# FFN up-projections: the 42-column tail of W2 packed into the last W1 chunk, with a new early handover from TensorE to VectorE

A Trainium2 kernel in raw Bass, reviewed for correctness before it was run.

## The reference

~~~python
import numpy as np
import jax
import jax.numpy as jnp
def _softmax(x, axis=-1):
    return jax.nn.softmax(x, axis=axis)
def _gelu(x):
    return jax.nn.gelu(x, approximate=True)
def _silu(x):
    return jax.nn.silu(x)
def _sigmoid(x):
    return jax.nn.sigmoid(x)
def _layernorm(x, axis=-1, eps=1e-05):
    m = jnp.mean(x, axis=axis, keepdims=True)
    v = jnp.var(x, axis=axis, keepdims=True)
    return (x - m) / jnp.sqrt(v + eps)
def _scatter_add(tgt, idx, src, axis=0):
    return tgt.at[idx].add(src)
def _segment_sum(src, seg, n):
    return jax.ops.segment_sum(src, seg, n)
kernel_name = 'mk_xattn_ffn_d1_seqx_r4_c22534'
def setup_inputs(seed: int=0):
    np.random.seed(seed)
    _w = jnp.asarray
    def _rec_inputs():
        import jax
        import jax.numpy as jnp
        _rk = jax.random.key(seed)
        x = -0.0002928 + 1 * jax.random.normal(jax.random.fold_in(_rk, 1), (8, 512, 256), jnp.float32)
        _lenS = 512 - jax.random.randint(jax.random.fold_in(_rk, 7), (8,), 0, max(1, 512 // 4) + 1, jnp.int32)
        _lenS2 = 1024 - jax.random.randint(jax.random.fold_in(_rk, 8), (8,), 0, max(1, 1024 // 4) + 1, jnp.int32)
        _ctx_1024P = jax.random.normal(jax.random.fold_in(_rk, 11), (8, 16, 256), jnp.float32)
        _ctx_1024c = jax.random.dirichlet(jax.random.fold_in(_rk, 511), 0.3 * jnp.ones((16,), jnp.float32), (8, 1024))
        _ctx_1024t = jnp.einsum('bsk,bkd->bsd', _ctx_1024c, _ctx_1024P)
        _ctx_1024t = _ctx_1024t * jax.lax.rsqrt(jnp.mean(jnp.square(_ctx_1024t)) + 1e-12) * 0.953939
        ctx_1024 = -1.39393e-06 + 0.999914 * (_ctx_1024t + 0.3 * jax.random.normal(jax.random.fold_in(_rk, 611), (8, 1024, 256), jnp.float32))
        _validS = jnp.arange(512)[None, :] < _lenS[:, None]
        _validS2 = jnp.arange(1024)[None, :] < _lenS2[:, None]
        _causal = jnp.tril(jnp.ones((512, 512), dtype=bool))
        mask_BxSxS2_bk0 = jnp.logical_not(jnp.broadcast_to(_validS2[:, None, :], (8, 512, 1024)))
        return (x, ctx_1024, mask_BxSxS2_bk0)
    x, ctx_1024, mask_BxSxS2_bk0 = _rec_inputs()
    def _L0_xattn_setup():
        import jax, jax.numpy as jnp
        import numpy as np
        D_MODEL = 256
        N_HEADS = 16
        HEAD_DIM = D_MODEL // N_HEADS
        BATCH = 2
        SEQ = 512
        key = jax.random.key(seed)
        ks = jax.random.split(key, 8)
        scale = 1.0 / np.sqrt(D_MODEL)
        q = jax.random.normal(ks[0], (BATCH, SEQ, D_MODEL), dtype=jnp.float32)
        k = jax.random.normal(ks[1], (BATCH, SEQ, D_MODEL), dtype=jnp.float32)
        v = jax.random.normal(ks[2], (BATCH, SEQ, D_MODEL), dtype=jnp.float32)
        mask = jax.random.bernoulli(ks[3], 0.1, (BATCH, SEQ, SEQ))
        w_q = jax.random.normal(ks[4], (D_MODEL, D_MODEL), dtype=jnp.float32) * scale
        w_k = jax.random.normal(ks[5], (D_MODEL, D_MODEL), dtype=jnp.float32) * scale
        w_v = jax.random.normal(ks[6], (D_MODEL, D_MODEL), dtype=jnp.float32) * scale
        w_o = jax.random.normal(ks[7], (D_MODEL, D_MODEL), dtype=jnp.float32) * scale
        return {'q': q, 'k': k, 'v': v, 'mask': mask, 'w_q': w_q, 'w_k': w_k, 'w_v': w_v, 'w_o': w_o}
    _L0_xattn_all = _L0_xattn_setup()
    _L0_xattn_in = {k: v for k, v in _L0_xattn_all.items() if k in ('w_q', 'w_k', 'w_v', 'w_o')}
    del _L0_xattn_all
    def _L0_ffn_setup():
        import math
        import jax, jax.numpy as jnp
        import numpy as np
        B, T, D = (4, 1024, 256)
        H = 16
        HD = D // H
        CAP = int(1024 * 0.125)
        DFF = int(D * 4 * 2 / 3)
        EPS = 1e-06
        def rmsnorm(x, g):
            return x * jax.lax.rsqrt(jnp.mean(x * x, axis=-1, keepdims=True) + EPS) * g
        key = jax.random.key(seed)
        ks = jax.random.split(key, 9)
        s = lambda k, shape: jax.random.normal(k, shape, jnp.float32) * 0.02
        return {'x': jax.random.normal(ks[0], (B, T, D), jnp.float32), 'w_router': s(ks[1], (D,)), 'W_qkv': s(ks[2], (3 * D, D)), 'W_out': s(ks[3], (D, D)), 'g1': jnp.ones((D,), jnp.float32), 'g2': jnp.ones((D,), jnp.float32), 'W1': s(ks[4], (DFF, D)), 'W2': s(ks[5], (DFF, D)), 'W3': s(ks[6], (D, DFF))}
    _L0_ffn_all = _L0_ffn_setup()
    _L0_ffn_in = {k: v for k, v in _L0_ffn_all.items() if k in ('w_router', 'W_qkv', 'W_out', 'g1', 'g2', 'W1', 'W2', 'W3')}
    del _L0_ffn_all
    return {'x': x, 'ctx_1024': ctx_1024, 'mask_BxSxS2_bk0': mask_BxSxS2_bk0, 'L0_xattn_w_q': _L0_xattn_in['w_q'], 'L0_xattn_w_k': _L0_xattn_in['w_k'], 'L0_xattn_w_v': _L0_xattn_in['w_v'], 'L0_xattn_w_o': _L0_xattn_in['w_o'], 'L0_ffn_w_router': _L0_ffn_in['w_router'], 'L0_ffn_W_qkv': _L0_ffn_in['W_qkv'], 'L0_ffn_W_out': _L0_ffn_in['W_out'], 'L0_ffn_g1': _L0_ffn_in['g1'], 'L0_ffn_g2': _L0_ffn_in['g2'], 'L0_ffn_W1': _L0_ffn_in['W1'], 'L0_ffn_W2': _L0_ffn_in['W2'], 'L0_ffn_W3': _L0_ffn_in['W3']}
def reference(x, ctx_1024, mask_BxSxS2_bk0, L0_xattn_w_q, L0_xattn_w_k, L0_xattn_w_v, L0_xattn_w_o, L0_ffn_w_router, L0_ffn_W_qkv, L0_ffn_W_out, L0_ffn_g1, L0_ffn_g2, L0_ffn_W1, L0_ffn_W2, L0_ffn_W3):
    import jax
    import jax.numpy as jnp
    def _L0_xattn_ref(q, k, v, mask, w_q, w_k, w_v, w_o):
        import jax, jax.numpy as jnp
        import numpy as np
        D_MODEL = 256
        N_HEADS = 16
        HEAD_DIM = D_MODEL // N_HEADS
        BATCH = 2
        SEQ = 512
        B, S, _ = q.shape
        def split_heads(x, w):
            y = x @ w.T
            return y.reshape(B, -1, N_HEADS, HEAD_DIM).transpose(0, 2, 1, 3)
        query = split_heads(q, w_q)
        key_ = split_heads(k, w_k)
        value = split_heads(v, w_v)
        scores = jnp.einsum('bhqd,bhkd->bhqk', query, key_) / np.sqrt(HEAD_DIM)
        scores = jnp.where(mask[:, None, :, :], jnp.float32(-1000000000.0), scores)
        attention = jax.nn.softmax(scores, axis=-1)
        out = jnp.einsum('bhqk,bhkd->bhqd', attention, value)
        out = out.transpose(0, 2, 1, 3).reshape(B, -1, N_HEADS * HEAD_DIM)
        return out @ w_o.T
    def _L0_ffn_ref(x, w_router, W_qkv, W_out, g1, g2, W1, W2, W3):
        import math
        import jax, jax.numpy as jnp
        import numpy as np
        B, T, D = (4, 1024, 256)
        H = 16
        HD = D // H
        CAP = int(1024 * 0.125)
        DFF = int(D * 4 * 2 / 3)
        EPS = 1e-06
        def rmsnorm(x, g):
            return x * jax.lax.rsqrt(jnp.mean(x * x, axis=-1, keepdims=True) + EPS) * g
        Bq, Tq, Dq = x.shape
        scores = x @ w_router
        _, idx = jax.lax.top_k(scores, CAP)
        x_sel = jnp.take_along_axis(x, idx[:, :, None], axis=1)
        h = rmsnorm(x_sel, g1)
        qkv = (h @ W_qkv.T).reshape(Bq, CAP, 3, H, HD)
        q, k, v = jnp.moveaxis(qkv, 2, 0)
        att = jnp.einsum('bqhd,bkhd->bhqk', q, k) / math.sqrt(HD)
        mask = jnp.triu(jnp.ones((CAP, CAP), bool), 1)
        att = jnp.where(mask, -jnp.inf, att)
        att = jax.nn.softmax(att, axis=-1)
        o = jnp.einsum('bhqk,bkhd->bqhd', att, v).reshape(Bq, CAP, Dq)
        x_attn = o @ W_out.T
        h2 = rmsnorm(x_sel + x_attn, g2)
        x_ff = jax.nn.silu(h2 @ W1.T) * (h2 @ W2.T) @ W3.T
        x_proc = x_sel + x_attn + x_ff
        out = x.at[jnp.arange(Bq)[:, None], idx].set(x_proc)
        return out
    x = x + _L0_xattn_ref(_layernorm(x, axis=-1), ctx_1024, ctx_1024, mask_BxSxS2_bk0, L0_xattn_w_q, L0_xattn_w_k, L0_xattn_w_v, L0_xattn_w_o)
    x = x + _L0_ffn_ref(_layernorm(x, axis=-1), L0_ffn_w_router, L0_ffn_W_qkv, L0_ffn_W_out, L0_ffn_g1, L0_ffn_g2, L0_ffn_W1, L0_ffn_W2, L0_ffn_W3)
    return x
_drawn_inputs = setup_inputs
def setup_inputs(seed=0):
    import zlib
    import numpy as np
    out = dict(_drawn_inputs(seed))
    spreads = {'L0_ffn_g1': (1.0, 0.6), 'L0_ffn_g2': (1.0, 0.6)}
    factors = {'L0_ffn_w_router': 4.586,
     'L0_ffn_W_qkv': 4.941,
     'L0_ffn_W_out': 4.664,
     'L0_ffn_W1': 8.0,
     'L0_ffn_W2': 8.0,
     'L0_ffn_W3': 8.0}
    for name, (base, spread) in spreads.items():
        noise = np.random.default_rng([zlib.crc32(name.encode()), seed]).standard_normal(out[name].shape)
        drawn = base * np.exp(spread * noise) if base else spread * noise
        out[name] = jnp.asarray(drawn.astype(out[name].dtype))
    for name, factor in factors.items():
        out[name] = (out[name] * factor).astype(out[name].dtype)
    return out
~~~

## The kernel before

This version passed the check below.

Parts that the change does not touch are left out, as marked.

~~~python
from contextlib import ExitStack
import concourse.bass as bass
from concourse import mybir
P = 128
B = 8
S = 512
SK = 1024
D = 256
H = 16
HD = D // H
HV = HD + 1
KC = D // P
QT = S // P
KT = SK // P
WORDS = SK // 4
M2 = 2
H8 = H // M2
G = 4
HG = H // G
STEPS = G * KT
N_PAIR = 3
CAP = 128
DFF = 682
FT = 6
BIG = 2.0 ** 30
DEN_LOW, DEN_HIGH = 2.0 ** -60, 2.0 ** 60
LN_EPS = 1e-5
RMS_EPS = 1e-6
F32 = mybir.dt.float32
BF16 = mybir.dt.bfloat16
U8 = mybir.dt.uint8
I32 = mybir.dt.int32
ALU = mybir.AluOpType
ACT = mybir.ActivationFunctionType
AX = mybir.AxisListType
MISC = 7
BANK_FIRST = {"xT0": 0, "xT1": 1, "K00": 2, "K01": 4, "Q0": 5, "valid": MISC}
BANK_LAST = {"wo": 0, "rows": 0, "spread": 4, "rank0": 4, "rank1": 4, "rank2": 4, "rank3": 4, "gather": 0, "hidT": 7, "k,q": 0, "v": 7, "pv": 7, "wout": 0,
             "hid2T": 1, "flag": 6, "u0": 7, "w0": 0, "u1": 1, "w1": 2, "down": 3}
FS_STEP = 17
PE_SLOT = [("P", "K00:1", 0, False), ("F", "wo0", 1, False), ("F", "wo1", 2, False), ("P", "V0", 3, True),
# ... lines 42 to 45 left out
           ("F", "pv", 20, False), ("P", "V3", 21, False), ("F", "wout", 22, False), ("P", "K10", 23, False), ("F", "hid2T", 24, False),
           ("F", "u0", 25, False), ("F", "w0", 26, False), ("F", "u1", 27, False), ("F", "w1", 28, False),
           ("F", "down:0", 29, False), ("F", "down:1", 30, False), ("X", "K00:0", 31, False)]
ACT_SLOT = [("P", "K00", 0), ("P", "K11", 5), ("F", "spread", 6), ("P", "xT0", 7), ("P", "xT1", 8), ("F", "hidT", 14),
            ("F", "v", FS_STEP), ("F", "fs", FS_STEP), ("P", "K01", 19), ("P", "differ", 21), ("P", "K10", 23), ("F", "hid2T", 24),
            ("F", "u0", 25), ("F", "u1", 27)]
DVE_ORDER = [("A", "norm3"), ("F", "wo0"), ("F", "wo1"), ("P", "V0"), ("F", "y"), ("P", "stats"), ("P", "xn"), ("F", "order0"),
             ("F", "order1"), ("N", "norm0"), ("F", "order2"), ("F", "order3"), ("P", "Q0"), ("P", "V1"), ("F", "selected"), ("P", "Q1"),
             ("F", "base"), ("F", "q"), ("N", "norm1a"), ("F", "k"), ("N", "norm1b"), ("P", "V2"), ("F", "pv"), ("P", "V3"), ("F", "wout"),
             ("N", "norm2"), ("F", "u0"), ("F", "w0"), ("F", "u1"), ("F", "w1"), ("F", "down")]
PE_SLOT_0 = [("I", "V0", 0, False), ("I", "V1", 1, False), ("I", "K10", 2, False),
             ("I", "V2", 3, False), ("I", "K11", 4, False), ("I", "V3", 5, False), ("I", "Q1", 6, False), ("P", "K00:0", 8, False),
# ... lines 58 to 67 left out
POOL_ORDER = [("F", "var"), ("P", "var"), ("F", "scatter"), ("F", "rms0"), ("F", "causal"), ("F", "rms1"), ("P", "differ"), ("F", "add")]
PE_FFN = ["wo", "spread", "gather", "hidT", "k,q", "v", "fs", "pv", "wout", "hid2T", "flag", "u0", "u1", "w0",
          "w1", "down:0", "down:1"]
ACT_FFN = ["rows", "hidT", "v", "fs", "hid2T", "u0", "u1"]
DVE_FFN = ["wo", "score", "rank0", "rank1", "rank2", "rank3", "gather", "check all", "k,q", "last base", "pv", "wout", "check", "u0", "u1", "w0", "w1",
           "down"]
POOL_FFN = ["root", "rms0", "causal", "rms1", "add"]
SPARE = { "spread": 13, "gather": 14, "hidT": 10, "pv": 14, "wout": 6, "hid2T": 10}
SPARE_FIRST = 18
SPARE_Q0 = 2
PE_FFN_MAX = ["wo0", "wo1", "spread", "gather", "hidT", "kq", "v", "sc0", "sc1", "sc2", "sc3", "pT0", "pT1", "pT2", "pT3",
              "pv", "wout", "hid2T", "u0", "w0", "u1", "w1", "down"]
ACT_FFN_MAX = ["spread", "hidT", "v", "exp0", "exp1", "pT0", "pT1", "pT2", "pT3", "hid2T", "u0", "u1"]
DVE_FFN_MAX = ["wo0", "wo1", "y", "rank0", "rank1", "rank2", "rank3", "gather", "base", "kq", "sc0", "sc1", "soft0", "sc2", "sc3", "soft1",
               "pv", "wout", "u0", "w0", "u1", "w1", "down"]
POOL_FFN_MAX = ["var", "rms0", "rms1", "add"]
def program(nc, io, out):
    with ExitStack() as top:
        sb = lambda name, shape, dt=F32: top.enter_context(nc.sbuf_tensor(name, shape, dt))
        sem = lambda name: top.enter_context(nc.semaphore(name))
        pair_bank = [top.enter_context(nc.psum_tensor(f"pair_bank{i}", [P, 2, 512], F32)) for i in range(N_PAIR)]
        o_bank = top.enter_context(nc.psum_tensor("o_bank", [P, 512], F32))
        m_bank = top.enter_context(nc.psum_tensor("m_bank", [P, 512], F32))
        bank = [pair_bank[i // 2][:, i % 2] for i in range(2 * N_PAIR)] + [o_bank[:], m_bank[:]]
        ident = sb("ident", [P, P])
        ones_col = sb("ones_col", [P, 1])
        iota_r = sb("iota_r", [P, CAP])
        before = sb("before", [P, QT, S], BF16)
        block_of = sb("block_of", [P, H8])
        parity = sb("parity", [P, 2])
        causal = sb("causal", [P, CAP])
        neg_half = sb("neg_half", [P, QT])
        wq, wk, wv = (sb(n, [P, KC, D]) for n in ("wq_sb", "wk_sb", "wv_sb"))
        wo = sb("wo", [P, KC, D])
        wqkv = sb("wqkv", [P, KC, 3 * D])
        wout = sb("wout", [P, KC, D])
        w1, w2 = (sb(n, [P, KC, FT * P]) for n in ("w1", "w2"))
        w3 = sb("w3", [P, FT, D])
        wr_b, g1_b, g2_b = (sb(n, [P, D]) for n in ("wr_b", "g1_b", "g2_b"))
        valid = sb("valid", [P, B, KT])
        all_valid = sb("all_valid", [P, KT])
        ctx_in = sb("ctx_in", [P, KC, SK])
        x_in = sb("x_in", [P, QT, D])
        mask_in = sb("mask_in", [P, QT, SK], U8)
        mask_words = mask_in[:].rearrange("p t k -> p (t k)").bitcast(I32)
        k_sb = [sb(f"k_sb{i}", [P, M2, SK]) for i in range(2)]
        q_sb = [sb(f"q_sb{i}", [P, M2, 2, S]) for i in range(2)]
        va = [sb(f"va{i}", [P, KT, H * HV + 16]) for i in range(2)]
        probs = [sb(f"probs{i}", [P, HG, S]) for i in range(2)]
# ... lines 117 to 119 left out
        xn = sb("xn", [P, QT, D])
        xn_t = sb("xn_t", [P, KC, S])
        o_blk = sb("o_blk", [P, S])
        o_nrm = sb("o_nrm", [P, S])
        o_t = sb("o_t", [P, KC, S])
        inv_all = sb("inv_all", [P, B * G, S // 32])
        x1 = sb("x1", [P, QT, D])
# ... lines 127 to 141 left out
        in_order = nc.dram_tensor("in_order", [CAP, D + 1], F32, kind="Internal").ap()
# ... lines 143 to 145 left out
        hid = sb("hid", [P, D])
        hid_t = sb("hid_t", [P, KC, CAP])
        hid2_t = sb("hid2_t", [P, KC, CAP])
        k_f = sb("k_f", [P, M2, CAP])
        q_f = sb("q_f", [P, M2, 2, CAP])
        v_s = sb("v_s", [P, H * HV + 16])
        p_f = sb("p_f", [P, HG, M2, 2, CAP])
        p_head = lambda h: p_f[:, h % H8 // 2, h // H8, h % 2]
        inv_f = sb("inv_f", [P, B, S // 32])
        f_nrm = sb("f_nrm", [P, KC, QT, 32])
        os_t = sb("os_t", [P, KC, CAP])
        att = sb("att", [P, D])
        half_tanh = [sb(f"half_tanh{r}", [P, 3 * P]) for r in range(2)]
        silu2 = [sb(f"silu2{r}", [P, 3 * P]) for r in range(2)]
        gate = sb("gate", [P, FT, P])
        differs = sb("differs", [P, B])
        checks = sb("checks", [P, 3])
        flags = sb("flags", [1, 3])
        flags_i = sb("flags_i", [1, 1], I32)
        w_in = {n: sem(f"{n}_in") for n in ("wk", "wv", "wq", "ffn_w", "rows", "ctx_half")}
        before_set, spare_done = sem("before_set"), sem("spare_done")
        consts, w_zero, w_perm, valid_ready, valid_t = (
            sem("consts"), sem("w_zero"), sem("w_perm"), sem("valid_ready"), sem("valid_t"))
        ctx_ready, ctx_free, x_ready, x_free = sem("ctx_ready"), sem("ctx_free"), sem("x_ready"), sem("x_free")
        mask_ready, mask_free, differ_ready = sem("mask_ready"), sem("mask_free"), sem("differ_ready")
        var_ready, rstd_ready, xn_ready, xT_sb = sem("var_ready"), sem("rstd_ready"), sem("xn_ready"), sem("xT_sb")
        k_sb_ready, v_sb_ready, q_sb_ready = sem("k_sb_ready"), sem("v_sb_ready"), sem("q_sb_ready")
        bank_free = [sem(f"bank_free{i}") for i in range(8)]
        done = {n: sem(f"{n}_done") for n in (
            "K", "V", "xT", "Q", "wo", "spread", "gather", "hidT", "kq", "v", "sc", "pT", "pv", "wout", "hid2T", "u",
            "w", "down", "flag")}
        s_ready, s_free = [sem(f"s_ready{i}") for i in range(N_PAIR)], [sem(f"s_free{i}") for i in range(N_PAIR)]
        o_ready, o_free, o_t_ready = sem("o_ready"), sem("o_free"), sem("o_t_ready")
        xres_in, x1_free = sem("xres_in"), sem("x1_free")
        var2_ready, rstd2_ready = sem("var2_ready"), sem("rstd2_ready")
        score_ready, all_ready, sel_ready, added, add_done = (
            sem("score_ready"), sem("all_ready"), sem("sel_ready"), sem("added"), sem("add_done"))
        rows_read, rows_copied = sem("rows_read"), sem("rows_copied")
        place_ready, rows_placed, xtok_in = sem("place_ready"), sem("rows_placed"), sem("xtok_in")
        ms_ready, rms_ready, hid_ready, hidT_sb = sem("ms_ready"), sem("rms_ready"), sem("hid_ready"), sem("hidT_sb")
        v_s_ready, kq_sb, pf_ready, pf_causal = sem("v_s_ready"), sem("kq_sb"), sem("pf_ready"), sem("pf_causal")
        os_ready, hid2_ready, hid2T_sb = sem("os_ready"), sem("hid2_ready"), sem("hid2T_sb")
        tanh_ready, tanh_free, gate_ready, delta_ready = (
            sem("tanh_ready"), sem("tanh_free"), sem("gate_ready"), sem("delta_ready"))
        base_ready, base_stored, checks_ready = sem("base_ready"), sem("base_stored"), sem("checks_ready")
        by_head = lambda t: t[:, 0:H * HV].rearrange("p (h c) -> p h c", c=HV)
        def load_ctx(sp, b):
            sp.wait_ge(ctx_free, 2)
            sp.sem_inc(ctx_free, -2)
            sp.dma_start(ctx_in[:], io["ctxT"][b].rearrange("(c p) k -> p c k", p=P)).then_inc(ctx_ready, 16)
        def load_x(sp, b):
            sp.wait_ge(x_free, 1)
            sp.sem_inc(x_free, -1)
            sp.dma_start(x_in[:], io["x"][b].rearrange("(t p) d -> p t d", p=P)).then_inc(x_ready, 16)
        def load_residual(sp, b):
            sp.wait_ge(x1_free, 1)
            sp.sem_inc(x1_free, -1)
            sp.dma_start(x1[:], io["x"][b].rearrange("(t p) d -> p t d", p=P)).then_inc(xres_in, 16)
        def load_mask(sp, b):
            sp.wait_ge(mask_free, 1)
            sp.sem_inc(mask_free, -1)
            sp.dma_start(mask_in[:], io["mask"][b].rearrange("(t p) k -> p t k", p=P)).then_inc(mask_ready, 16)
        def store(sp, b):
            sp.wait_ge(base_ready, 1)
# ... lines 210 to 219 left out
        def product(dst, pairs, begins=True, ends=True):
            for n, (a, c) in enumerate(pairs):
                for j in strips:
                    last = nc.tensor.matmul(dst[j], a[:, j], c, start=(begins and n == 0),
                                            stop=(ends and n == len(pairs) - 1))
            return last
        def share(part, n):
# ... lines 227 to 235 left out
        def pe_project(pe, stage, i, part=None):
            if stage[0] == "K":
                m, half = int(stage[1]), int(stage[2])
                if stage == "K00" and part != 1:
                    pe.wait_ge(ctx_ready, 16)
                    pe.sem_inc(ctx_ready, -16)
                dst = bank[i] if part == 1 else take_bank(pe, i)
                last = product(dst, [(wk[:, c, m * P:(m + 1) * P], ctx_in[:, c, half * 512:(half + 1) * 512])
                                     for c in share(part, KC)], part != 1, part != 0)
                if part != 0:
                    last.then_inc(done["K"], 1)
# ... lines 247 to 271 left out
        def pe_ffn(pe, stage, i, part=None):
# ... lines 273 to 306 left out
            elif stage == "hidT":
                pe.wait_ge(hid_ready, 1)
                pe.sem_inc(hid_ready, -1)
                dst = take_bank(pe, i)
                transposes(dst, [hid[:, c * P:(c + 1) * P] for c in range(KC)]).then_inc(done["hidT"], 1)
            elif stage in ("q", "k"):
                if stage == "q":
# ... lines 314 to 316 left out
                for n in range(2):
                    first = (D if stage == "k" else 0) + n * P
                    last = product(dst[:, n * CAP:(n + 1) * CAP], [(wqkv[:, c, first:first + P], hid_t[:, c]) for c in range(KC)])
                last.then_inc(done["kq"], 1)
            elif stage == "k,q":
                pe.wait_ge(hidT_sb, 1)
                pe.sem_inc(hidT_sb, -1)
                for e in range(2):
                    dst = take_bank(pe, i + e)
                    for n in range(2):
                        first = (D if e == 0 else 0) + n * P
                        last = product(dst[:, n * CAP:(n + 1) * CAP],
                                       [(wqkv[:, c, first:first + P], hid_t[:, c]) for c in range(KC)])
                    last.then_inc(done["kq"], 1)
            elif stage == "kq":
# ... lines 332 to 334 left out
                for n, first in enumerate((D, D + P, 0, P)):
                    last = product(dst[:, n * CAP:(n + 1) * CAP],
                                   [(wqkv[:, c, first:first + P], hid_t[:, c]) for c in range(KC)])
                last.then_inc(done["kq"], 1)
            elif stage == "v":
                dst = take_bank(pe, i)
                product(dst[:, 0:D], [(hid_t[:, c], wqkv[:, c, 2 * D:3 * D]) for c in range(KC)]).then_inc(done["v"], 1)
            elif stage == "pv":
                pe.wait_ge(pf_causal, 1)
# ... lines 344 to 359 left out
            elif stage == "hid2T":
                pe.wait_ge(hid2_ready, 1)
                pe.sem_inc(hid2_ready, -1)
                dst = take_bank(pe, i)
                transposes(dst, [x_res[:, c * P:(c + 1) * P] for c in range(KC)]).then_inc(done["hid2T"], 1)
            elif stage in ("u0", "u1", "w0", "w1"):
                r = int(stage[1])
                if stage == "u0":
                    pe.wait_ge(hid2T_sb, 1)
                    pe.sem_inc(hid2T_sb, -1)
                w = w1 if stage[0] == "u" else w2
                dst = take_bank(pe, i)
                for f in range(3):
                    last = product(dst[:, f * P:(f + 1) * P],
                                   [(w[:, c, (3 * r + f) * P:(3 * r + f + 1) * P], hid2_t[:, c]) for c in range(KC)])
                last.then_inc(done[stage[0]], 1)
            elif stage == "down":
                pe.wait_ge(gate_ready, 2 if part is None else 1)
                pe.sem_inc(gate_ready, -2 if part is None else -1)
                dst = bank[i] if part == 1 else take_bank(pe, i)
                last = product(dst[:, 0:D], [(gate[:, f], w3[:, f]) for f in share(part, FT)], part != 1, part != 0)
                if part != 0:
                    last.then_inc(done["down"], 1)
            elif stage == "flag":
                pe.wait_ge(o_free, 1)
                pe.wait_ge(checks_ready, 1)
                pe.sem_inc(checks_ready, -1)
                nc.tensor.matmul(bank[i][0:1, 0:3], ones_col[:], checks[:], start=True, stop=True).then_inc(done["flag"], 1)
# ... lines 388 to 393 left out
        def ring(b, s, e, after=0):
            n = STEPS * b + s + max(b - 1, 0) + (b > 0 and s > FS_STEP) + after
            return (2 * n + e) % N_PAIR
        def pe_ffn_scores(pe, b, s):
# ... lines 398 to 403 left out
            for m in range(M2):
                for r in range(HG):
                    rows = slice(32 * r, 32 * r + 32)
                    last = nc.tensor.matmul(pair_bank[pairs[r // 2]][:, r % 2, m * D:(m + 1) * D], k_f[rows, m], q_f[rows, m],
                                            start=True, stop=True)
                    if m == M2 - 1 and r % 2 == 1:
                        last.then_inc(s_ready[pairs[r // 2]], 1)
        def pe_scores(pe, b, s):
            fresh = {0: 1, KT // 2: 1, 2 * KT: 2}.get(s, 0) if b == 0 else {0: 4}.get(s, 0)
            if fresh:
                pe.wait_ge(k_sb_ready, fresh)
# ... lines 415 to 428 left out
        def pe_values(pe, b, s):
# ... lines 430 to 432 left out
            if t == 0:
                pe.wait_ge(o_free, 1)
                pe.sem_inc(o_free, -1)
            if g == 0 and t % 2 == 0:
                pe.wait_ge(v_sb_ready, 1)
                pe.sem_inc(v_sb_ready, -1)
# ... lines 439 to 472 left out
        def act_ffn(act, stage, i):
# ... lines 474 to 501 left out
            elif stage in ("u0", "u1"):
                r = int(stage[1])
                act.wait_ge(done["u"], 1)
                act.sem_inc(done["u"], -1)
                act.wait_ge(tanh_free, 1)
                act.sem_inc(tanh_free, -1)
                nc.scalar.activation(half_tanh[r][:], bank[i][:, 0:3 * P], ACT.Tanh, scale=0.5).then_inc(tanh_ready, 1)
        def act_ffn_scores(act, b, s):
            for e in range(2):
# ... lines 511 to 534 left out
        def dve_project(dve, stage, b, i, ok, general=False):
# ... lines 536 to 571 left out
            elif stage[0] == "Q":
                m = int(stage[1])
                dve.wait_ge(done["Q"], 1)
                dve.sem_inc(done["Q"], -1)
                nc.vector.tensor_scalar(q_sb[b % 2][:, m, 0], bank[i], parity[:, 0:1], None, ALU.mult).then_inc(q_sb_ready, 1)
                nc.vector.tensor_scalar(q_sb[b % 2][:, m, 1], bank[i], parity[:, 1:2], None, ALU.mult).then_inc(bank_free[i], 1)
                dve.drain().then_inc(q_sb_ready, 1)
        def square_sum(dve, src, col):
# ... lines 580 to 588 left out
        def dve_ffn(dve, stage, b, i):
# ... lines 590 to 666 left out
            elif stage in ("gather", "selected"):
# ... lines 668 to 683 left out
                nc.vector.scalar_tensor_tensor(out=hid[:], in0=x_sel, scalar=ms[:, 0:1], in1=g1_b[:],
                                               op0=ALU.mult, op1=ALU.mult).then_inc(hid_ready, 1)
            elif stage in ("base", "last base"):
                if stage == "last base":
# ... lines 688 to 691 left out
            elif stage == "q":
                dve.wait_ge(done["kq"], 1)
                dve.sem_inc(done["kq"], -1)
                for par in range(2):
                    last = nc.vector.tensor_scalar(q_f[:, :, par], bank[i][:, 0:D].rearrange("p (m k) -> p m k", m=M2),
                                                   parity[:, par:par + 1], None, ALU.mult)
                last.then_inc(bank_free[i], 1)
            elif stage == "k":
# ... lines 700 to 703 left out
            elif stage == "k,q":
# ... lines 705 to 709 left out
                for par in range(2):
                    last = nc.vector.tensor_scalar(q_f[:, :, par], bank[i + 1][:, 0:D].rearrange("p (m k) -> p m k", m=M2),
                                                   parity[:, par:par + 1], None, ALU.mult)
                last.then_inc(bank_free[i + 1], 1)
                dve.drain().then_inc(kq_sb, 1)
            elif stage == "kq":
# ... lines 716 to 718 left out
                for par in range(2):
                    last = nc.vector.tensor_scalar(q_f[:, :, par], bank[i][:, D:2 * D].rearrange("p (m k) -> p m k", m=M2),
                                                   parity[:, par:par + 1], None, ALU.mult)
                last.then_inc(bank_free[i], 1)
                dve.drain().then_inc(kq_sb, 1)
            elif stage == "pv":
# ... lines 725 to 732 left out
                for par in range(2):
                    nc.vector.tensor_tensor(f_nrm[:, :, :, par * HD:(par + 1) * HD], sums[:, :, par, :, 0:HD],
                                            inv[:, :, par].unsqueeze(3).broadcast_to([P, M2, QT, HD]), ALU.mult)
                dve.drain()
                nc.vector.transpose(os_t[:].rearrange("p m k -> p (m k)"), f_nrm[:].rearrange("p m c r -> p (m c r)")
                                    ).then_inc(os_ready, 1)
            elif stage == "wout":
                dve.wait_ge(done["wout"], 1)
                dve.sem_inc(done["wout"], -1)
                nc.vector.tensor_tensor(x_res[:], x_sel, bank[i][:, 0:D], ALU.add)
                dve.drain()
                square_sum(dve, x_res[:], 2)
                nc.vector.tensor_copy(att[:], bank[i][:, 0:D]).then_inc(bank_free[i], 1)
                dve.wait_ge(rms_ready, 1)
                dve.sem_inc(rms_ready, -1)
                nc.vector.scalar_tensor_tensor(out=x_res[:], in0=x_res[:], scalar=ms[:, 2:3], in1=g2_b[:],
                                               op0=ALU.mult, op1=ALU.mult).then_inc(hid2_ready, 1)
            elif stage in ("u0", "u1"):
                r = int(stage[1])
                dve.wait_ge(tanh_ready, 1)
                dve.sem_inc(tanh_ready, -1)
                nc.vector.scalar_tensor_tensor(out=silu2[r][:], in0=half_tanh[r][:], scalar=1.0, in1=bank[i][:, 0:3 * P],
                                               op0=ALU.add, op1=ALU.mult).then_inc(bank_free[i], 1)
                dve.drain().then_inc(tanh_free, 1)
            elif stage in ("w0", "w1"):
                r = int(stage[1])
                dve.wait_ge(done["w"], 1)
                dve.sem_inc(done["w"], -1)
                nc.vector.scalar_tensor_tensor(out=gate[:, 3 * r:3 * r + 3].rearrange("p f k -> p (f k)"), in0=bank[i][:, 0:3 * P],
                                               scalar=0.5, in1=silu2[r][:], op0=ALU.mult, op1=ALU.mult
                                               ).then_inc(bank_free[i], 1)
                dve.drain().then_inc(gate_ready, 1)
            elif stage == "check all":
                nc.vector.tensor_scalar(ties[0][:], inv_all[:].rearrange("p n c -> p (n c)"), DEN_LOW, None, ALU.is_ge)
                dve.drain()
                nc.vector.scalar_tensor_tensor(out=ties[0][:], in0=inv_all[:].rearrange("p n c -> p (n c)"), scalar=DEN_HIGH,
                                               in1=ties[0][:], op0=ALU.is_le, op1=ALU.mult, accum_out=checks[:, 0:1])
                dve.wait_ge(mask_free, 1)
                nc.vector.tensor_reduce(checks[:, 1:2], differs[:], op=ALU.add, axis=AX.X)
            elif stage == "check":
                nc.vector.tensor_scalar(ties[0][:, 0:B * S // 32], inv_f[:].rearrange("p b c -> p (b c)"), DEN_LOW, None,
                                        ALU.is_ge)
                dve.drain()
                nc.vector.scalar_tensor_tensor(out=ties[0][:, 0:B * S // 32], in0=inv_f[:].rearrange("p b c -> p (b c)"),
                                               scalar=DEN_HIGH, in1=ties[0][:, 0:B * S // 32], op0=ALU.is_le, op1=ALU.mult,
                                               accum_out=checks[:, 2:3])
                dve.drain().then_inc(checks_ready, 1)
            elif stage == "down":
                dve.wait_ge(done["down"], 1)
                dve.sem_inc(done["down"], -1)
                nc.vector.tensor_tensor(att[:], att[:], bank[i][:, 0:D], ALU.add).then_inc(bank_free[i], 1)
                dve.drain().then_inc(delta_ready, 1)
        def pool_project(pool, stage):
            if stage == "var":
# ... lines 787 to 799 left out
        def pool_ffn(pool, stage, n=None):
# ... lines 801 to 824 left out
            elif stage == "add":
                pool.wait_ge(base_stored, 16)
                pool.sem_inc(base_stored, -16)
                pool.wait_ge(delta_ready, 1)
                pool.sem_inc(delta_ready, -1)
                nc.gpsimd.indirect_dma_start(out.rearrange("b s d -> (b s) d"), bass.IndirectOffsetOnAxis(row_of[:, 0:1], 0),
                                             att[:], None, compute_op=ALU.add).then_inc(added, 16)
# ... lines 832 to 834 left out
            elif stage in ("rms0", "rms1"):
                col = 2 * int(stage[3])
                pool.wait_ge(ms_ready, 1)
                pool.sem_inc(ms_ready, -1)
                nc.gpsimd.tensor_scalar(ms[:, col + 1:col + 2], ms[:, col:col + 1], 1.0 / D, RMS_EPS, ALU.mult, ALU.add)
                pool.drain()
                nc.gpsimd.tensor_tensor(ms[:, col:col + 1], ms[:, col + 1:col + 2], neg_half[:, 0:1], ALU.pow
# ... lines 842 to 845 left out
        with ExitStack() as ctx:
            own = lambda name, shape, dt=F32: ctx.enter_context(nc.sbuf_tensor(name, shape, dt))
# ... lines 848 to 853 left out
            def _(sp):
                def load_mask_and_row(b):
                    load_mask(sp, b)
                    sp.dma_start(mask_row[:], io["mask"][b, 0].partition_broadcast(P)).then_inc(mask_ready, 16)
                load_x(sp, 0)
                for w, n, s in ((w_perm_in[0], "wkT", "wk"), (w_perm_in[1], "wqT", "wq")):
                    sp.dma_start(w, io[n].rearrange("(c p) n -> p c n", p=P)).then_inc(w_in[s], 16)
                sp.wait_ge(ctx_free, 2)
                sp.sem_inc(ctx_free, -2)
                for e, ready in enumerate((ctx_ready, w_in["ctx_half"])):
                    keys = slice(e * 512, (e + 1) * 512)
                    sp.dma_start(ctx_in[:, :, keys], io["ctxT"][0].rearrange("(c p) k -> p c k", p=P)[:, :, keys]
                                 ).then_inc(ready, 16)
                sp.dma_start(wv[:], io["wvT"].rearrange("(c p) n -> p c n", p=P)).then_inc(w_in["wv"], 16)
                for b in range(B):
                    sp.dma_start(rows_u8[b * KT:(b + 1) * KT], io["mask"][b, 0].rearrange("(t p) -> t p", p=P)
                                 ).then_inc(w_in["rows"], 16)
                load_residual(sp, 0)
                load_x(sp, 1)
                load_mask_and_row(0)
                load_ctx(sp, 1)
                sp.wait_ge(w_zero, 1)
                sp.sem_inc(w_zero, -1)
                sp.dma_start(wo[:], io["woT"].rearrange("(c p) n -> p c n", p=P)).then_inc(w_in["ffn_w"], 16)
                sp.dma_start(wqkv[:], io["wqkvT"].rearrange("(c p) n -> p c n", p=P)).then_inc(w_in["ffn_w"], 16)
                sp.dma_start(wout[:], io["woutT"].rearrange("(c p) n -> p c n", p=P)).then_inc(w_in["ffn_w"], 16)
                sp.dma_start(w1[:, :, 0:DFF], io["w1T"].rearrange("(c p) n -> p c n", p=P)).then_inc(w_in["ffn_w"], 16)
                sp.dma_start(w2[:, :, 0:DFF], io["w2T"].rearrange("(c p) n -> p c n", p=P)).then_inc(w_in["ffn_w"], 16)
                full = DFF // P
                sp.dma_start(w3[:, 0:full], io["w3T"][0:full * P].rearrange("(c p) n -> p c n", p=P)
                             ).then_inc(w_in["ffn_w"], 16)
                sp.dma_start(w3[0:DFF - full * P, full], io["w3T"][full * P:DFF]).then_inc(w_in["ffn_w"], 16)
                for dst, name in ((wr_b, "w_router"), (g1_b, "g1"), (g2_b, "g2")):
                    sp.dma_start(dst[:], io[name].partition_broadcast(P)).then_inc(w_in["ffn_w"], 16)
                for b in range(B):
                    if b + 2 < B:
                        load_x(sp, b + 2)
                    if b > 0:
                        load_selected(sp, b - 1)
                        load_residual(sp, b)
                        store(sp, b - 1)
                    if b + 1 < B:
                        load_mask_and_row(b + 1)
                    if b + 2 < B:
                        load_ctx(sp, b + 2)
                store(sp, B - 1)
            N_FFN_W = 10
            @block.gpsimd
            def _(pool):
                nc.gpsimd.memset(before[:], 1.0).then_inc(before_set, 1)
                nc.gpsimd.memset(ident[:], 0.0)
                nc.gpsimd.memset(neg_half[:], -0.5)
                nc.gpsimd.memset(causal[:], 0.0)
                nc.gpsimd.memset(block_of[:], 1.0)
                nc.gpsimd.memset(ones_col[:], 1.0)
                nc.gpsimd.memset(all_valid[:], 1.0)
                nc.gpsimd.memset(va[0][:, :, H * HV:], 1.0)
                pool.drain()
                nc.gpsimd.affine_select(out=ident[:], in_=ident[:], compare_op=ALU.not_equal, fill=1.0, base=0,
                                        pattern=[[-1, P]], channel_multiplier=1)
                nc.gpsimd.affine_select(out=block_of[:], in_=block_of[:], compare_op=ALU.is_ge, fill=0.0,
                                        base=0, pattern=[[-HD, H8]], channel_multiplier=1)
                pool.drain()
                nc.gpsimd.affine_select(out=block_of[:], in_=block_of[:], compare_op=ALU.is_gt, fill=0.0,
                                        base=HD, pattern=[[HD, H8]], channel_multiplier=-1)
                pool.drain().then_inc(consts, 1)
                pool_project(pool, "var")
                nc.gpsimd.memset(w1[:, :, DFF:], 0.0)
                nc.gpsimd.memset(w2[:, :, DFF:], 0.0)
                nc.gpsimd.memset(w3[:, DFF // P], 0.0)
                pool.drain().then_inc(w_zero, 1)
                nc.gpsimd.memset(va[1][:, :, H * HV:], 1.0)
                nc.gpsimd.memset(v_s[:], 1.0)
                nc.gpsimd.iota(y_tok[:, :, D], pattern=[[P, QT]], base=0, channel_multiplier=1,
                               allow_small_or_imprecise_dtypes=True)
                nc.gpsimd.iota(iota_r[:], pattern=[[1, CAP]], base=0, channel_multiplier=0,
                               allow_small_or_imprecise_dtypes=True)
                pool.wait_ge(spare_done, 1)
                for t in range(QT):
                    nc.gpsimd.affine_select(out=before[:, t], in_=before[:, t], compare_op=ALU.is_gt, fill=0.0,
                                            base=t * P, pattern=[[-1, S]], channel_multiplier=1)
# ... lines 935 to 947 left out
            def _(act):
                for n, (w, s) in enumerate(((wk, "wk"), (wq, "wq"))):
                    act.wait_ge(w_in[s], 16)
                    for c in range(KC):
                        nc.scalar.activation(w[:, c].rearrange("p (m h d) -> p m h d", m=M2, h=H8),
                                             w_perm_in[n][:, c].rearrange("p (m d h) -> p m h d", m=M2, h=H8), ACT.Copy)
# ... lines 954 to 956 left out
                for b in range(B):
                    todo = slots(b, ACT_SLOT if b > 0 else ACT_SLOT_0)
                    for s in range(STEPS):
                        act_scores(act, b, s)
                        for stage, at, kind in todo:
                            if at == s and kind in ("P", "I", "X"):
                                act_project(act, stage, b if stage == "differ" else b + {"I": 0, "P": 1, "X": 2}[kind], MISC)
                            elif at == s and stage == "fs":
                                act_ffn_scores(act, b, s)
                            elif at == s:
# ... lines 967 to 974 left out
            def _(dve):
# ... lines 976 to 988 left out
                dve_project(dve, "xn", 0, MISC, None)
                dve.wait_ge(w_in["rows"], 16 * B)
                nc.vector.tensor_scalar(rows[:], rows_u8[:], -1.0, 1.0, ALU.mult, ALU.add).then_inc(valid_ready, 1)
                dve.wait_ge(valid_t, 1)
                nc.vector.tensor_copy(valid[:].rearrange("p b t -> p (b t)"), bank[BANK_FIRST["valid"]][:, 0:B * KT]
# ... lines 994 to 996 left out
                for b in range(B):
                    if b == 1:
                        dve.wait_ge(consts, 2)
                        dve.wait_ge(w_in["ffn_w"], 16 * N_FFN_W)
                    for stage, kind in slots(b, DVE_ORDER if b > 0 else DVE_ORDER_0):
                        dve.drain()
# ... lines 1003 to 1027 left out
            def _(pe):
# ... lines 1029 to 1041 left out
                pe_project(pe, "xT1", BANK_FIRST["xT1"])
                pe.wait_ge(w_in["ctx_half"], 16)
                pe_project(pe, "K01", BANK_FIRST["K01"], 0)
                valid_keys()
# ... lines 1046 to 1048 left out
                spare_products(SPARE_Q0, o_bank[:]).then_inc(spare_done, 1)
                pe.wait_ge(w_in["wv"], 16)
                for i in range(4):
                    pe.wait_ge(bank_free[i], 1)
                for b in range(B):
                    todo = slots(b, PE_SLOT if b > 0 else PE_SLOT_0)
                    if b == 1:
                        pe.wait_ge(w_in["ffn_w"], 16 * N_FFN_W)
                    for s in range(STEPS):
                        if b == 0 and s == 1:
# ... lines 1059 to 1090 left out
        with ExitStack() as ctx:
            own = lambda name, shape, dt=F32: ctx.enter_context(nc.sbuf_tensor(name, shape, dt))
# ... lines 1093 to 1099 left out
            gsem = lambda name: top.enter_context(nc.semaphore(name))
# ... lines 1101 to 1326 left out
def kernel(**inputs):
# ... lines 1328 to 1353 left out
    io = {n: nc.dram_tensor(f"in_{n}", v.shape, mybir.dt.from_np(v.dtype), kind="ExternalInput").ap()
          for n, v in arrays.items()}
    out = nc.dram_tensor("out_dram", (B, S, D), mybir.dt.float32, kind="ExternalOutput").ap()
# ... lines 1357 to 1360 left out
~~~

## The change

DFF is 682, so the sixth 128-column chunk of W1 and of W2 holds only 42 real columns each. The change stores W2's last 42 columns in the unused part of W1's last chunk, at column offset 64. One product in stage `u1` then yields both tails, and stage `w1` drops from three chunk products to two. TensorE computes the shared chunk first and signals `rest_done`, so VectorE can lift the W2 tail into `w_rest`, scaled by 0.5, while the other two `u1` chunks are still being computed. The last gate chunk is formed on 42 partitions, over rows that are zeroed once.

~~~diff
--- before.py
+++ after.py
@@ -21,8 +21,10 @@
 N_PAIR = 3
 CAP = 128
 DFF = 682
 FT = 6
+REST = DFF - (FT - 1) * P
+W2_REST = 64
 BIG = 2.0 ** 30
 DEN_LOW, DEN_HIGH = 2.0 ** -60, 2.0 ** 60
 LN_EPS = 1e-5
 RMS_EPS = 1e-6
@@ -100,9 +102,9 @@
         wq, wk, wv = (sb(n, [P, KC, D]) for n in ("wq_sb", "wk_sb", "wv_sb"))
         wo = sb("wo", [P, KC, D])
         wqkv = sb("wqkv", [P, KC, 3 * D])
         wout = sb("wout", [P, KC, D])
-        w1, w2 = (sb(n, [P, KC, FT * P]) for n in ("w1", "w2"))
+        w1, w2 = sb("w1", [P, KC, FT * P]), sb("w2", [P, KC, (FT - 1) * P])
         w3 = sb("w3", [P, FT, D])
         wr_b, g1_b, g2_b = (sb(n, [P, D]) for n in ("wr_b", "g1_b", "g2_b"))
         valid = sb("valid", [P, B, KT])
         all_valid = sb("all_valid", [P, KT])
@@ -156,8 +158,9 @@
         os_t = sb("os_t", [P, KC, CAP])
         att = sb("att", [P, D])
         half_tanh = [sb(f"half_tanh{r}", [P, 3 * P]) for r in range(2)]
         silu2 = [sb(f"silu2{r}", [P, 3 * P]) for r in range(2)]
+        w_rest = sb("w_rest", [REST, P])
         gate = sb("gate", [P, FT, P])
         differs = sb("differs", [P, B])
         checks = sb("checks", [P, 3])
         flags = sb("flags", [1, 3])
@@ -184,10 +187,10 @@
         place_ready, rows_placed, xtok_in = sem("place_ready"), sem("rows_placed"), sem("xtok_in")
         ms_ready, rms_ready, hid_ready, hidT_sb = sem("ms_ready"), sem("rms_ready"), sem("hid_ready"), sem("hidT_sb")
         v_s_ready, kq_sb, pf_ready, pf_causal = sem("v_s_ready"), sem("kq_sb"), sem("pf_ready"), sem("pf_causal")
         os_ready, hid2_ready, hid2T_sb = sem("os_ready"), sem("hid2_ready"), sem("hid2T_sb")
-        tanh_ready, tanh_free, gate_ready, delta_ready = (
-            sem("tanh_ready"), sem("tanh_free"), sem("gate_ready"), sem("delta_ready"))
+        rest_done, tanh_ready, tanh_free, gate_ready, delta_ready = (
+            sem("rest_done"), sem("tanh_ready"), sem("tanh_free"), sem("gate_ready"), sem("delta_ready"))
         base_ready, base_stored, checks_ready = sem("base_ready"), sem("base_stored"), sem("checks_ready")
         by_head = lambda t: t[:, 0:H * HV].rearrange("p (h c) -> p h c", c=HV)
         def load_ctx(sp, b):
             sp.wait_ge(ctx_free, 2)
@@ -368,11 +371,13 @@
                     pe.wait_ge(hid2T_sb, 1)
                     pe.sem_inc(hid2T_sb, -1)
                 w = w1 if stage[0] == "u" else w2
                 dst = take_bank(pe, i)
-                for f in range(3):
+                for f in {"u1": (2, 0, 1), "w1": (0, 1)}.get(stage, (0, 1, 2)):
                     last = product(dst[:, f * P:(f + 1) * P],
                                    [(w[:, c, (3 * r + f) * P:(3 * r + f + 1) * P], hid2_t[:, c]) for c in range(KC)])
+                    if stage == "u1" and f == 2:
+                        last.then_inc(rest_done, 1)
                 last.then_inc(done[stage[0]], 1)
             elif stage == "down":
                 pe.wait_ge(gate_ready, 2 if part is None else 1)
                 pe.sem_inc(gate_ready, -2 if part is None else -1)
@@ -748,19 +753,27 @@
                 nc.vector.scalar_tensor_tensor(out=x_res[:], in0=x_res[:], scalar=ms[:, 2:3], in1=g2_b[:],
                                                op0=ALU.mult, op1=ALU.mult).then_inc(hid2_ready, 1)
             elif stage in ("u0", "u1"):
                 r = int(stage[1])
+                if r == 1:
+                    dve.wait_ge(rest_done, 1)
+                    dve.sem_inc(rest_done, -1)
+                    nc.vector.tensor_scalar(w_rest[:], bank[i][W2_REST:W2_REST + REST, 2 * P:3 * P], 0.5, None, ALU.mult)
                 dve.wait_ge(tanh_ready, 1)
                 dve.sem_inc(tanh_ready, -1)
                 nc.vector.scalar_tensor_tensor(out=silu2[r][:], in0=half_tanh[r][:], scalar=1.0, in1=bank[i][:, 0:3 * P],
                                                op0=ALU.add, op1=ALU.mult).then_inc(bank_free[i], 1)
                 dve.drain().then_inc(tanh_free, 1)
             elif stage in ("w0", "w1"):
                 r = int(stage[1])
+                if r == 1:
+                    nc.vector.tensor_tensor(gate[0:REST, FT - 1], w_rest[:], silu2[r][0:REST, 2 * P:3 * P], ALU.mult)
                 dve.wait_ge(done["w"], 1)
                 dve.sem_inc(done["w"], -1)
-                nc.vector.scalar_tensor_tensor(out=gate[:, 3 * r:3 * r + 3].rearrange("p f k -> p (f k)"), in0=bank[i][:, 0:3 * P],
-                                               scalar=0.5, in1=silu2[r][:], op0=ALU.mult, op1=ALU.mult
+                n = 3 - r
+                nc.vector.scalar_tensor_tensor(out=gate[:, 3 * r:3 * r + n].rearrange("p f k -> p (f k)"),
+                                               in0=bank[i][:, 0:n * P], scalar=0.5, in1=silu2[r][:, 0:n * P],
+                                               op0=ALU.mult, op1=ALU.mult
                                                ).then_inc(bank_free[i], 1)
                 dve.drain().then_inc(gate_ready, 1)
             elif stage == "check all":
                 nc.vector.tensor_scalar(ties[0][:], inv_all[:].rearrange("p n c -> p (n c)"), DEN_LOW, None, ALU.is_ge)
@@ -877,9 +890,12 @@
                 sp.dma_start(wo[:], io["woT"].rearrange("(c p) n -> p c n", p=P)).then_inc(w_in["ffn_w"], 16)
                 sp.dma_start(wqkv[:], io["wqkvT"].rearrange("(c p) n -> p c n", p=P)).then_inc(w_in["ffn_w"], 16)
                 sp.dma_start(wout[:], io["woutT"].rearrange("(c p) n -> p c n", p=P)).then_inc(w_in["ffn_w"], 16)
                 sp.dma_start(w1[:, :, 0:DFF], io["w1T"].rearrange("(c p) n -> p c n", p=P)).then_inc(w_in["ffn_w"], 16)
-                sp.dma_start(w2[:, :, 0:DFF], io["w2T"].rearrange("(c p) n -> p c n", p=P)).then_inc(w_in["ffn_w"], 16)
+                w2_in = io["w2T"].rearrange("(c p) n -> p c n", p=P)
+                whole = (FT - 1) * P
+                sp.dma_start(w2[:], w2_in[:, :, 0:whole]).then_inc(w_in["ffn_w"], 16)
+                sp.dma_start(w1[:, :, whole + W2_REST:whole + W2_REST + REST], w2_in[:, :, whole:DFF]).then_inc(w_in["ffn_w"], 16)
                 full = DFF // P
                 sp.dma_start(w3[:, 0:full], io["w3T"][0:full * P].rearrange("(c p) n -> p c n", p=P)
                              ).then_inc(w_in["ffn_w"], 16)
                 sp.dma_start(w3[0:DFF - full * P, full], io["w3T"][full * P:DFF]).then_inc(w_in["ffn_w"], 16)
@@ -896,9 +912,9 @@
                         load_mask_and_row(b + 1)
                     if b + 2 < B:
                         load_ctx(sp, b + 2)
                 store(sp, B - 1)
-            N_FFN_W = 10
+            N_FFN_W = 11
             @block.gpsimd
             def _(pool):
                 nc.gpsimd.memset(before[:], 1.0).then_inc(before_set, 1)
                 nc.gpsimd.memset(ident[:], 0.0)
@@ -918,9 +934,9 @@
                                         base=HD, pattern=[[HD, H8]], channel_multiplier=-1)
                 pool.drain().then_inc(consts, 1)
                 pool_project(pool, "var")
                 nc.gpsimd.memset(w1[:, :, DFF:], 0.0)
-                nc.gpsimd.memset(w2[:, :, DFF:], 0.0)
+                nc.gpsimd.memset(gate[:, FT - 1], 0.0)
                 nc.gpsimd.memset(w3[:, DFF // P], 0.0)
                 pool.drain().then_inc(w_zero, 1)
                 nc.gpsimd.memset(va[1][:, :, H * HV:], 1.0)
                 nc.gpsimd.memset(v_s[:], 1.0)
~~~

## The check

The check is the build for the chip, then a run in the instruction-level simulator with its race detector on. The run must end, and the outputs must be finite and agree with the reference within bounds. The ways it can end:

A. it passes
B. a data race: two accesses to the same memory (SBUF, PSUM or DRAM) that nothing orders, a PSUM bank conflict among them
C. a semaphore race: a wait that different increments can meet, or an increment or clear that is not ordered with a wait and can change what the wait sees
D. deadlock or hang: instructions wait on each other for ever, whether the build finds the cycle, the simulator stops, or the run times out
E. NaN or inf turns up in an output or on the way
F. wrong values: finite, but they differ from the reference by more than the check allows
G. a read of memory that was never written or still holds another tile's data, or an access out of bounds
H. the build refuses the kernel: no space, an operand or instruction that the hardware rules do not allow, or a check of the builder such as low-precision accumulation
I. the chip stops the program with an error

## The review, before the run

**PSUM bank of `u1` (least trust).** TensorE now runs the chunks as `"u1": (2, 0, 1)`. It raises `rest_done` after chunk 2, then writes columns 0:256 of the same `dst` with chunks 0 and 1.

VectorE waits only on `rest_done`. It then reads `bank[i][W2_REST:W2_REST + REST, 2 * P:3 * P]`, which is partitions 64–105, columns 256–383. Three chunks of 128 fp32 columns take 1536 bytes, so all three lie in one 2 KiB bank. Chunks 0 and 1 write all 128 partitions, including quadrants 2 and 3, which VectorE is reading.

The bytes are disjoint, but the bank and the quadrants are shared. The Trainium skill (PSUM — Partial Sum Buffer) says that TensorE writing and VectorE reading one bank × quadrant collide even at disjoint columns. It adds that the hardware raises an error rather than arbitrating.

Nothing orders the read against the two later products. `done["u"]` comes after them, but VectorE reaches it only through `tanh_ready`, which it waits on after the read. At KC = 2, at least four matmuls follow the signal, so the overlap is the intended case.

There is a second unordered pair on this bank. ScalarE's Tanh reads `bank[i][:, 0:3 * P]` after `done["u"]`, and nothing makes it wait for the `w_rest` read. Before the change, every access to this bank was handed over whole: PE, then ACT by `done["u"]`, then DVE by `tanh_ready`, then `bank_free`.

**Bank reuse.** `bank_free` still comes from the later `silu2` instruction on the same queue, so PE's next use follows the `w_rest` read. Safe.

**`rest_done` counts.** There is one increment per `u1` and one wait with a decrement of 1 per DVE `u1`. The next increment lies a batch later, behind DVE work. The `u1`, `w1` order holds in all the visible stage lists. Safe, and no cycle appears.

**Layout.** REST = 682 − 640 = 42. W2's tail goes to w1 columns 704–745 and W1's own data ends at 681, so they are disjoint. Chunk 5 covers 640–767, which puts the W2 tail on output partitions 64–105. Start 64 with 42 partitions is a legal quadrant start. `w2` is 640 wide, and stage `w1` reads at most column (3+1+1)·128 = 640. Safe.

**Zeroing and DMA.** Pool clears `w1[:, :, DFF:]` and `gate[:, FT - 1]`, drains and raises `w_zero`. SP waits for that before both w1 loads. DVE and PE wait for `ffn_w` at b = 1, which also orders the gate memset before its first write. The loads are wo, wqkv, wout, w1, w2, the w1 tail, two of w3 and three broadcasts. That is 11, which matches `N_FFN_W = 11`.

**`w_rest` and `silu2`.** The `dve.drain()` ending `u1` separates their writes from the tensor_tensor in `w1`. Both inputs of that instruction start at partition 0.

**`gate`.** Columns 3:5 come from the bank and chunk 5 rows 0–41 from `w_rest`. Rows 42–127 stay zero and meet zero rows of `w3`. The write now precedes the wait on `done["w"]`, but DVE passed the previous batch's `done["down"]` earlier, so PE has finished reading. `gate_ready` follows a drain after both writes.

**Numerics.** The gate is still 0.5·w·(1 + tanh(u/2))·u. The extra Tanh values on partitions 64–105 are finite and never used. The later `start` flags clear only written-bits, so chunk 2's data survives, as it did for earlier chunks in the old order.

**Space.** `w2` shrinks by 1024 bytes per partition and `w_rest` takes 512. Safe.

The remaining doubt is whether the detector judges PSUM by bank or by byte. By byte, everything is ordered and the kernel would pass.

A 0.31, B 0.60, C 0.02, D 0.01, E 0.01, F 0.01, G 0.01, H 0.02, I 0.01.

Forecast: B.

## The result

The version failed with a data race.

~~~text
PsumBankConflict: PSUM bank conflict (core 0): DVE READ(m_bank) and the earlier PE WRITE(m_bank) both use PSUM bank 7, partitions 64-95, and nothing orders them: the earlier instruction is PE instruction #1280 and engine DVE is only synchronized with PE instructions through #1265. Two engines may not access one 2048-byte PSUM bank within the same 32-partition quadrant at the same time, reads included and whether or not their bytes overlap (here partitions 64-95 on PE and 64-105 on DVE): the bank is one single-ported RAM per partition and the hardware does not arbitrate. On trn2 the NEFF runs to completion and NRT reports TRAINIUM_NC_ERROR_TYPE_PSUM_COLLISION (NRT_EXEC_COMPLETED_WITH_ERR, code 1004), a colliding read can return corrupted data and a colliding Activation or DVE write is mostly dropped; measured for every pairing of a PE write, an Activation read or write and a DVE read or write in one block, clean across quadrants and across banks. Order the two with a semaphore wait, or put them on different banks. (neuron-cc's scheduler fences such pairs, in a pass concourse does not run; Tile serializes the accesses to each PSUM bank.)
Prior Instruction I-6500 :  PE Matmult out=[dt.float32@m_bank_set+32896:[[512, 32], [1, 128]]] in=[dt.float32@hid2_t_set+128:[[256, 128], [1, 128]], dt.float32@w1_set+1344:[[1536, 128], [1, 32]]] start_tensor_calc=False stop_tensor_calc=True tile_size=(128, 32) tile_position=(0, 64) 
Current Instruction I-3177 : DVE TensorScalarPtr out=[dt.float32@w_rest_set:[[128, 42], [1, 128]]] in=[dt.float32@m_bank_set+33024:[[512, 42], [1, 128]], 0.5] op0=AluOpType.mult reverse0=False op1=AluOpType.bypass reverse1=False apply_transpose=False is_tensor_scalar_addr=False is_scalar_tensor_tensor=False is_tensor_tensor_scan=False negate_second_output=False 
~~~

## The repair

A later version passed the same check. Against the failing version:

~~~diff
--- before.py
+++ after.py
@@ -182,20 +182,20 @@
         xres_in, x1_free = sem("xres_in"), sem("x1_free")
         var2_ready, rstd2_ready = sem("var2_ready"), sem("rstd2_ready")
         score_ready, all_ready, sel_ready, added, add_done = (
             sem("score_ready"), sem("all_ready"), sem("sel_ready"), sem("added"), sem("add_done"))
         rows_read, rows_copied = sem("rows_read"), sem("rows_copied")
         place_ready, rows_placed, xtok_in = sem("place_ready"), sem("rows_placed"), sem("xtok_in")
         ms_ready, rms_ready, hid_ready, hidT_sb = sem("ms_ready"), sem("rms_ready"), sem("hid_ready"), sem("hidT_sb")
         v_s_ready, kq_sb, pf_ready, pf_causal = sem("v_s_ready"), sem("kq_sb"), sem("pf_ready"), sem("pf_causal")
         os_ready, hid2_ready, hid2T_sb = sem("os_ready"), sem("hid2_ready"), sem("hid2T_sb")
-        rest_done, tanh_ready, tanh_free, gate_ready, delta_ready = (
-            sem("rest_done"), sem("tanh_ready"), sem("tanh_free"), sem("gate_ready"), sem("delta_ready"))
+        tanh_ready, tanh_free, gate_ready, delta_ready = (
+            sem("tanh_ready"), sem("tanh_free"), sem("gate_ready"), sem("delta_ready"))
         base_ready, base_stored, checks_ready = sem("base_ready"), sem("base_stored"), sem("checks_ready")
         by_head = lambda t: t[:, 0:H * HV].rearrange("p (h c) -> p h c", c=HV)
         def load_ctx(sp, b):
             sp.wait_ge(ctx_free, 2)
             sp.sem_inc(ctx_free, -2)
             sp.dma_start(ctx_in[:], io["ctxT"][b].rearrange("(c p) k -> p c k", p=P)).then_inc(ctx_ready, 16)
         def load_x(sp, b):
             sp.wait_ge(x_free, 1)
             sp.sem_inc(x_free, -1)
@@ -366,23 +366,21 @@
                 dst = take_bank(pe, i)
                 transposes(dst, [x_res[:, c * P:(c + 1) * P] for c in range(KC)]).then_inc(done["hid2T"], 1)
             elif stage in ("u0", "u1", "w0", "w1"):
                 r = int(stage[1])
                 if stage == "u0":
                     pe.wait_ge(hid2T_sb, 1)
                     pe.sem_inc(hid2T_sb, -1)
                 w = w1 if stage[0] == "u" else w2
                 dst = take_bank(pe, i)
-                for f in {"u1": (2, 0, 1), "w1": (0, 1)}.get(stage, (0, 1, 2)):
+                for f in range(2 if stage == "w1" else 3):
                     last = product(dst[:, f * P:(f + 1) * P],
                                    [(w[:, c, (3 * r + f) * P:(3 * r + f + 1) * P], hid2_t[:, c]) for c in range(KC)])
-                    if stage == "u1" and f == 2:
-                        last.then_inc(rest_done, 1)
                 last.then_inc(done[stage[0]], 1)
             elif stage == "down":
                 pe.wait_ge(gate_ready, 2 if part is None else 1)
                 pe.sem_inc(gate_ready, -2 if part is None else -1)
                 dst = bank[i] if part == 1 else take_bank(pe, i)
                 last = product(dst[:, 0:D], [(gate[:, f], w3[:, f]) for f in share(part, FT)], part != 1, part != 0)
                 if part != 0:
                     last.then_inc(done["down"], 1)
             elif stage == "flag":
@@ -748,26 +746,25 @@
                 dve.drain()
                 square_sum(dve, x_res[:], 2)
                 nc.vector.tensor_copy(att[:], bank[i][:, 0:D]).then_inc(bank_free[i], 1)
                 dve.wait_ge(rms_ready, 1)
                 dve.sem_inc(rms_ready, -1)
                 nc.vector.scalar_tensor_tensor(out=x_res[:], in0=x_res[:], scalar=ms[:, 2:3], in1=g2_b[:],
                                                op0=ALU.mult, op1=ALU.mult).then_inc(hid2_ready, 1)
             elif stage in ("u0", "u1"):
                 r = int(stage[1])
-                if r == 1:
-                    dve.wait_ge(rest_done, 1)
-                    dve.sem_inc(rest_done, -1)
-                    nc.vector.tensor_scalar(w_rest[:], bank[i][W2_REST:W2_REST + REST, 2 * P:3 * P], 0.5, None, ALU.mult)
                 dve.wait_ge(tanh_ready, 1)
                 dve.sem_inc(tanh_ready, -1)
-                nc.vector.scalar_tensor_tensor(out=silu2[r][:], in0=half_tanh[r][:], scalar=1.0, in1=bank[i][:, 0:3 * P],
-                                               op0=ALU.add, op1=ALU.mult).then_inc(bank_free[i], 1)
+                last = nc.vector.scalar_tensor_tensor(out=silu2[r][:], in0=half_tanh[r][:], scalar=1.0, in1=bank[i][:, 0:3 * P],
+                                                      op0=ALU.add, op1=ALU.mult)
+                if r == 1:
+                    last = nc.vector.tensor_scalar(w_rest[:], bank[i][W2_REST:W2_REST + REST, 2 * P:3 * P], 0.5, None, ALU.mult)
+                last.then_inc(bank_free[i], 1)
                 dve.drain().then_inc(tanh_free, 1)
             elif stage in ("w0", "w1"):
                 r = int(stage[1])
                 if r == 1:
                     nc.vector.tensor_tensor(gate[0:REST, FT - 1], w_rest[:], silu2[r][0:REST, 2 * P:3 * P], ALU.mult)
                 dve.wait_ge(done["w"], 1)
                 dve.sem_inc(done["w"], -1)
                 n = 3 - r
                 nc.vector.scalar_tensor_tensor(out=gate[:, 3 * r:3 * r + n].rearrange("p f k -> p (f k)"),
~~~

## Which parts matter

Each of these was run through the same check:

- only the part of the repair at lines 375 to 379 (from `for f in {"u1": (2, 0, 1), "w1": (0, 1)}.get(stage, (0, 1, 2)):`) of the failing version: deadlocked ("DeadlockException: Deadlock detected! / simulate(): machine quiescent with 5 timeline(s) still parked — deadlock: /   core 0 I-1212: parked on SemWait { wait: SyncWait { sync_type: semaphore, id: 155, ant_name: Some("s_ready1"), wait_mode: sem_ge_imm, wait_value: Some(1), wait_reg: None }, receive_overhead_ns: 4 }")
- only the part of the repair at lines 757 to 764 (from `if r == 1:`) of the failing version: passed the check

## Why

**The fault.** In stage `u1`, TensorE runs the chunks as `"u1": (2, 0, 1)` and signals early:

`if stage == "u1" and f == 2:` / `last.then_inc(rest_done, 1)`

Chunks 0 and 1 then go into the same `dst`, which is one 2048-byte bank. VectorE waits only for `rest_done` before it reads `bank[i][W2_REST:W2_REST + REST, 2 * P:3 * P]`. The columns differ, but the bank is the same and so are the 32-partition quadrants.

**The message, by numbers.** A row of the bank is 512 elements.
- The DVE read starts at 33024 = 64·512 + 256, which is partition 64, column 256, with 42 partitions. This is the `w_rest` read.
- The PE write starts at 32896 = 64·512 + 128, which is partition 64, columns 128–255, with 32 partitions. Its weights start at 1344 = 768 + 512 + 64, so c = 1, chunk 4 of w1 (r = 1, f = 1), strip at 64.

Each product issues 2 × 4 matmuls, since the message shows 32-column tiles. DVE is synchronized through #1265. If that is the last matmul of chunk 2, chunk 0 is #1266–1273 and chunk 1 is #1274–1281. Its c = 1 strips are then #1278–1281, and the strip at 64 is #1280, the number reported. The message does not say which batch this is. Bank 7 is `MISC`, whereas `BANK_LAST` gives `u1` bank 1.

**A second unordered pair.** ScalarE's Tanh reads the same bank after `done["u"]`. In the failing version the `w_rest` read is not ordered against it either. No run reported this pair.

**The cure.** The VectorE part of the repair passed the check alone. It moves the `w_rest` read behind `dve.wait_ge(tanh_ready, 1)`. The chain is then last `u1` matmul, `done["u"]`, Tanh, `tanh_ready`, read, so the read follows both TensorE and ScalarE. This is real ordering, not a silenced check.

The same part puts `last.then_inc(bank_free[i], 1)` on the later of the two bank reads. By the code this belongs to the cure. Had `bank_free` stayed on the `silu2` instruction, `w_rest` would be read after the bank was released. That variant was not run.

**What is not the cause.** With the VectorE part alone, TensorE keeps the order (2, 0, 1) and raises a `rest_done` that nobody awaits, and the check still passes. The restored `range` loop and the removed semaphore are therefore tidying.

The TensorE part alone deadlocked. In code order, TensorE's `u1` is the only place that raised `rest_done`, and that increment is gone. VectorE's `u1` still executes `dve.wait_ge(rest_done, 1)` ahead of its `bank_free[i]` and `tanh_free` increments, and ahead of `w1` with its `gate_ready`. So VectorE waits for an increment that no instruction makes, and what TensorE needs from VectorE after that, such as this `bank_free[i]` or the `gate_ready` of `w1`, does not come. The printed line shows one of five parked timelines, a wait on `s_ready1`. That semaphore is raised by TensorE, so the line shows a consequence. The wait on `rest_done` as the root is read from the code, not from the message.

The packing itself is unchanged in the repair and passed: the W2 tail in `w1`, the narrower `w2`, `N_FFN_W = 11`, the zeroed `gate` chunk and the `tensor_tensor` in `w1`.

**Not settled.** No run shows whether the early handover could be kept by placing the shared chunk in another bank (not run), nor what time the repair gives up.

## On a chip

Yes: the Trainium skill, page "PSUM — Partial Sum Buffer", records that a TensorE write and a VectorE read of one bank and quadrant at the same time raise a collision error even at disjoint columns, and that the reader mostly gets wrong data. Here corrupted values would pass from `w_rest` into the last chunk of `gate`. The code releases VectorE with 16 matmuls to that bank still to come, but no run above shows how often the accesses would coincide.

## The review in hindsight

The review was right, and it named the pair the tool reported. The deciding step was to ask what TensorE still does after the new signal: "It raises `rest_done` after chunk 2, then writes columns 0:256 of the same `dst` with chunks 0 and 1." It then compared the accesses by bank and quadrant: "The bytes are disjoint, but the bank and the quadrants are shared." It also noted that `done["u"]` reaches VectorE only through `tanh_ready`, after the read. That is the path the repair uses.

Two flaws are real. It left 0.31 on a pass because of "whether the detector judges PSUM by bank or by byte", although ending B of the check names a PSUM bank conflict and the rule it had just cited is stated by bank and quadrant. And "By byte, everything is ordered" is loose: by byte the remaining pairs are disjoint, or are two reads of the same bytes, and they are still unordered.

The review's "at least four matmuls follow the signal" is a safe lower bound. The 32-column tiles in the message make it 16.

## What to carry to other kernels

When a change signals part of a PSUM bank early so that another engine can start reading, list what the producer still writes to that bank after the signal. The Trainium skill's page "PSUM — Partial Sum Buffer" sets the unit as bank × 32-partition quadrant, so disjoint columns do not help, and two engines' reads count as well. When a read of the bank is added or moved, put the release of the bank on the last read, and remove a semaphore's increment and its wait together: taking out only the increment deadlocked here.
